# A change to a kernel

A Trainium2 kernel in raw Bass. Each change is traced through the code before it is run; then its result is given, and at the end why.

## The inputs

From the reference program:

~~~python
kernel_name = 'mk_adaln_d1_jaxref_r4_47b42b'
~~~

The reference program's inputs, by name, type and shape:

~~~text
L0_attn_input_: float32 [4, 512, 512]
L0_attn_in_proj_w: float32 [3136, 512]
L0_attn_conv1d_weight: float32 [2048, 1, 4]
L0_attn_conv1d_bias: float32 [2048]
L0_attn_z_bias: float32 [1024]
L0_attn_D: float32 [64]
L0_attn_out_proj_w: float32 [512, 1024]
L0_ffn_weight: float32 [512, 512]
L0_ffn_bias: float32 [512]
L0_c: float32 [4, 512]
L0_wmod: float32 [512, 3072]
~~~

## The kernel

This version passes the check below. Parts that the changes do not touch are left out, as marked.

~~~python
from contextlib import ExitStack
import concourse.bass as bass
from concourse import mybir
F32 = mybir.dt.float32
F32R = mybir.dt.float32r
ALU = mybir.AluOpType
ACT = mybir.ActivationFunctionType
P = 128
NB, L, D = 4, 512, 512
DI, NG, NS, NH = 1024, 8, 64, 64
HD = DI // NH
HG = NH // NG
# ... lines 13 to 20 left out
NT = 6
# ... lines 22 to 48 left out
def adaln_kernel(nc, x, w_in, conv_w, conv_b, z_bias, d_skip, w_out, w_ffn, b_ffn, cond, w_mod, out):
    with ExitStack() as ctx:
# ... lines 51 to 64 left out
        s.w_lo, s.w_place = overlaid(nc, ctx, "w_lo", [P, NT, KC, P])
# ... lines 66 to 74 left out
        s.w_hi, late = overlaid(nc, ctx, "w_hi", [P, NT, KC, P])
# ... lines 76 to 115 left out
    s.wabs, s.wdiag = s.att[:, 0, :], s.att[:, 1, :].rearrange("p (r n) -> p r n", r=4)
    s.wsta, s.wmv = sb("wsta", [P, 2, 6]), sb("wmv", [P, 2, 2])
    s.d_y = [sem(f"d_y{t}") for t in range(4)]
    s.d_x = [sem(f"d_x{t}") for t in range(4)]
    s.d_gate, s.d_bias = [sem(f"d_gate{b}") for b in range(NB)], sem("d_bias")
    s.w_abs, s.w_stats, s.w_mean, s.w_diag, s.w_step, s.w_sign, s.al_pe, s.al_done = (
        sem(n) for n in ("w_abs", "w_stats", "w_mean", "w_diag", "w_step", "w_sign", "al_pe", "al_done"))
def tile_rows(gp, t):
    if t < 2:
        return (2 * gp + t) * P
    if t < 4:
        return gp * P + (DI if t == 2 else DI + NG * NS)
    return (2 * gp + t - 4) * P + DI + 2 * NG * NS
def prologue(nc, s, x, w_in, conv_w, conv_b, z_bias, d_skip, cond, w_mod):
    with ExitStack() as ctx:
        def sb(name, shape, dt=F32):
            return ctx.enter_context(nc.sbuf_tensor("p_" + name, shape, dt))
        def sem(name):
            return ctx.enter_context(nc.semaphore("p_" + name))
        scT = sb("scT", [P, KC, NB])
        wm = sb("wm", [P, 2, KC, D])
        xt, xn = sb("xt", [P, 4, D]), sb("xn", [P, 2, D])
        st, mv, rstd = sb("st", [P, 2, 6]), sb("mv", [P, 2, 2]), sb("rstd", [P, 2, 2])
        half = sb("half", [P, 1])
        hf = sb("hf", [P, 2, L])
        stage = sb("stage", [R_ALL, 2 * HG * Q])
        lstage = sb("lstage", [R_ALL, 2 * U_TOK])
        wa_hi, wa_lo = sb("wa_hi", [P, KC, 192], F32R), sb("wa_lo", [P, KC, 192], F32R)
        wraw, wst = sb("wraw", [P, 2, D]), sb("wst", [P, 2, 2 * P])
        rows, rabs, rsg = sb("rows", [NB, 2, D]), sb("rabs", [NB, 2, D]), sb("rsg", [NB, 2, D])
        c4, th4, sc4 = rsg[:, 0, :], rabs[:, 0, :], rabs[:, 1, :]
        chunk_on = sb("chunk_on", [P, L])
        dcol = sb("dcol", [P, 1])
        R_, E_, DEN, SV, TT_, PL, DT, TMP = [sb(f"a{i}", [P, 2, L]) for i in range(8)]
        cde = sb("cde", [P, 2, NC])
        wa_raw = TMP[0:NH, 0, :]
        d_c, d_wa, d_small, d_scr, d_gate = sem("d_c"), sem("d_wa"), sem("d_small"), sem("d_scr"), sem("d_gate")
        d_x, d_wm, d_w = [sem(f"d_x{i}") for i in range(4)], [sem(f"d_wm{i}") for i in range(2)], [sem(f"d_w{i}") for i in range(2)]
        konst, kcopy = sem("konst"), sem("kcopy")
        sc_ready, sct_pe, sct_ready = sem("sc_ready"), sem("sct_pe"), sem("sct_ready")
        th_ready, mod_pe, mod_ready = sem("th_ready"), sem("mod_pe"), sem("mod_ready")
        gate_abs, gate_v, gate_ready = sem("gate_abs"), sem("gate_v"), sem("gate_ready")
        ln_bn, ln_st, ln_eps, ln_rs, ln_n = sem("ln_bn"), sem("ln_st"), sem("ln_eps"), sem("ln_rs"), sem("ln_n")
        t_pe, h_hi, h_act = sem("t_pe"), sem("h_hi"), sem("h_act")
        h_lo = [sem("h_lo_pool"), sem("h_lo_dve")]
        wa_pe, wa_act, wa_dve, gpc_half = sem("wa_pe"), sem("wa_act"), sem("wa_dve"), sem("gpc_half")
        wt_pe, w_act, w_pool = sem("wt_pe"), sem("w_act"), sem("w_pool")
        a_pe, we_pe, we_ev = sem("a_pe"), sem("we_pe"), sem("we_ev")
        a_exp, a_act, a_v, a_pool = ([sem(f"{n}{i}") for i in range(2)] for n in ("a_exp", "a_act", "a_v", "a_pool"))
        N_SMALL = 10 + 2
        A_SUM, A_END, A_LO, A_DD = 17, 18, 19, 21
        B_HI, B_EA, B_CD, B_WE, B_NEG = 1, 2, 3, 4, 5
        SEC = [1, 0, 4, 3, 2, 5]
        MOD, DTB, GATE, WB, WE = (s.bank[6], s.bank[2]), s.bank[0:2], s.bank[3:5], s.bank[5:7], (s.bank[7], s.bank[0])
        block = ctx.enter_context(nc.Block())
        @block.sync
        def _(sp):
            wmv = w_mod.rearrange("(k p) n -> p k n", p=P)
            xv = x.rearrange("b (t p) d -> (b t) p d", p=P)
            def load_x(i):
                if i >= 4:
                    sp.wait_ge(ln_n, i - 3)
                sp.dma_start(xt[:, i % 4, :], xv[i]).then_inc(d_x[i % 4], 16)
            def load_section(n):
                if n >= 2:
                    sp.wait_ge(mod_pe, n - 1)
                sp.dma_start(wm[:, n % 2, :, :], wmv[:, :, SEC[n] * D:(SEC[n] + 1) * D]).then_inc(d_wm[n % 2], 16)
            def load_weights(t):
                if t >= 2:
                    sp.wait_ge(wt_pe, 2 * (t - 2) + 2)
                sp.dma_start(wraw[:, t % 2, :], w_in[tile_rows(0, t):tile_rows(0, t) + P, :]).then_inc(d_w[t % 2], 16)
            sp.dma_start(c4, cond).then_inc(d_c, 16)
            load_section(0)
            load_x(0)
            load_x(1)
            load_section(1)
            load_x(2)
            load_x(3)
            sp.dma_start(wa_raw, w_in[2 * DI + 2 * NG * NS:, :]).then_inc(d_wa, 16)
            for i in range(4, 16):
# ... lines 196 to 205 stand in the diff
                sp.dma_start(s.dd_d[rows2, :], DEN[:, pb, :]).then_inc(d_scr, 16)
                sp.wait_ge(a_v[pb], A_LO)
                sp.dma_start(s.a_d[0, rows2, :], E_[:, pb, :]).then_inc(d_scr, 16)
                sp.dma_start(s.a_d[1, rows2, :], SV[:, pb, :]).then_inc(d_scr, 16)
                sp.wait_ge(a_act[pb], B_NEG)
                sp.dma_start(s.na_d[0, rows2, :], R_[:, pb, :]).then_inc(d_scr, 16)
                sp.wait_ge(a_pool[pb], 1)
                sp.dma_start(s.na_d[1, rows2, :], PL[:, pb, :]).then_inc(d_scr, 16)
                sp.dma_start(s.ea_d[rows2, :], TT_[:, pb, :]).then_inc(d_scr, 16)
                for q in range(2):
                    b = 2 * pb + q
                    with nc.allow_non_contiguous_dma(reason="a few decays per head"):
                        sp.dma_start(s.cd_d[:, b * NC:(b + 1) * NC], cde[64 * q:64 * q + 64, pb, :]).then_inc(d_scr, 16)
            sp.wait_ge(gate_ready, 2)
            sp.dma_start(s.g_d.rearrange("g b d -> b g d"), rows[:, :, :]).then_inc(d_gate, 16)
            sp.wait_ge(d_scr, 16 * 16)
            sp.wait_ge(d_gate, 16)
        @block.gpsimd
        def _(pool):
            pool.memset(half[:, :], -0.5).then_inc(konst, 1)
            pool.wait_ge(konst, 1)
            pool.memset(s.ident[:, :], 0.0).then_inc(konst, 1)
            pool.wait_ge(konst, 2)
            pool.affine_select(out=s.ident[:, :], in_=s.ident[:, :], compare_op=ALU.not_equal, fill=1.0,
                               base=0, pattern=[[-1, P]], channel_multiplier=1).then_inc(konst, 1)
            pool.wait_ge(konst, 3)
            pool.memset(wa_hi[:, :, :].bitcast(F32), 0.0).then_inc(konst, 1)
            pool.wait_ge(konst, 4)
            pool.memset(wa_lo[:, :, :].bitcast(F32), 0.0).then_inc(konst, 1)
            def low_part(n):
                b, k = n // KC, n % KC
                pool.wait_ge(h_act, n + 1)
                pool.tensor_tensor(s.h_lo[:, b, k, :], hf[:, n % 2, :], s.h_hi[:, b, k, :].bitcast(F32),
                                   ALU.subtract).then_inc(h_lo[0], 1)
            def decay_constants():
                pool.memset(stage[:, :], 0.0).then_inc(konst, 1)
                pool.wait_ge(konst, 6)
                pool.memset(lstage[0:64, :], 0.0).then_inc(konst, 1)
                pool.wait_ge(konst, 7)
                pool.memset(lstage[64:R_ALL, :], 1.0).then_inc(konst, 1)
                pool.wait_ge(konst, 8)
                pool.memset(chunk_on[:, :], 1.0).then_inc(konst, 1)
                mrow = stage[0:64, :].rearrange("p (h s) -> p h s", s=Q)
                pool.wait_ge(konst, 9)
                pool.affine_select(out=mrow, in_=mrow, compare_op=ALU.is_ge, fill=-BIG,
                                   base=0, pattern=[[0, 2 * HG], [1, Q]], channel_multiplier=-1).then_inc(konst, 1)
                lrow = lstage[0:64, :].rearrange("p (r z) -> p r z", z=Q)
                pool.wait_ge(konst, 10)
                pool.affine_select(out=lrow, in_=lrow, compare_op=ALU.not_equal, fill=1.0,
                                   base=0, pattern=[[0, 4], [-1, Q]], channel_multiplier=1).then_inc(konst, 1)
                drow = stage[64:80, :].rearrange("p (q h s) -> p q h s", q=2, h=HG)
                pool.wait_ge(konst, 11)
                pool.affine_select(out=drow, in_=drow, compare_op=ALU.not_equal, fill=1.0,
                                   base=0, pattern=[[0, 2], [-1, HG], [0, Q]], channel_multiplier=1).then_inc(konst, 1)
                pool.wait_ge(konst, 12)
                pool.affine_select(out=drow, in_=drow, compare_op=ALU.not_equal, fill=1.0,
                                   base=-HG, pattern=[[0, 2], [-1, HG], [0, Q]], channel_multiplier=1).then_inc(konst, 1)
                ones = lstage[64:R_ALL, :].rearrange("p (q c z) -> p q c z", q=2, c=2)
                even, odd = ones[:, :, 0, :], ones[:, :, 1, :]
                pool.wait_ge(konst, 13)
                pool.affine_select(out=even, in_=even, compare_op=ALU.is_ge, fill=0.0,
                                   base=17, pattern=[[0, 2], [0, Q]], channel_multiplier=-1).then_inc(konst, 1)
                pool.wait_ge(konst, 14)
                pool.affine_select(out=odd, in_=odd, compare_op=ALU.is_ge, fill=0.0,
                                   base=-18, pattern=[[0, 2], [0, Q]], channel_multiplier=1).then_inc(konst, 1)
                cmv = chunk_on[:, :].rearrange("p (c q) -> p c q", q=Q)
                pool.wait_ge(konst, 15)
                pool.affine_select(out=cmv, in_=cmv, compare_op=ALU.not_equal, fill=0.0,
                                   base=0, pattern=[[0, NC], [1, Q]], channel_multiplier=0).then_inc(konst, 1)
            for i in range(16 + 5):
                if i < 16:
                    pool.wait_ge(ln_st, i + 1)
                    if i >= 2:
                        pool.wait_ge(ln_n, i - 1)
                    pool.tensor_scalar(rstd[:, i % 2, 0:1], mv[:, i % 2, 1:2], EPS, None, ALU.add).then_inc(ln_eps, 1)
                    pool.wait_ge(ln_eps, i + 1)
                    pool.tensor_tensor(rstd[:, i % 2, 1:2], rstd[:, i % 2, 0:1], half[:, :], ALU.pow).then_inc(ln_rs, 1)
                if i >= 5 and i % 2 == 1:
                    low_part(i - 5)
            pool.wait_ge(konst, 5)
# ... lines 286 to 290 left out
            def weights(n):
                t, w = n // 2, slice(2 * (n % 2), 2 * (n % 2) + 2)
                pool.wait_ge(w_act, n + 1)
                pool.tensor_tensor(s.w_lo[:, t, w, :], wst[:, n % 2, :].rearrange("p (k r) -> p k r", k=2),
                                   s.w_hi[:, t, w, :].bitcast(F32), ALU.subtract).then_inc(w_pool, 1)
            for pb in range(2):
                for n in range(NT * pb, NT * pb + NT):
                    weights(n)
# ... lines 299 to 416 left out
                link(pb, dve.reciprocal(den, dt))
                linked(pb)
                link(pb, dve.tensor_scalar(den, den, dcol[:, 0:1], None, ALU.mult))
                assert done[pb] == A_DD
            modulation(2)
            modulation(3)
            dve.wait_ge(gate_abs, 2)
            for n in range(2):
                dve.tensor_scalar(rsg[:, n, :], GATE[n][0:NB, :], 0.0, 2.0, ALU.is_ge, ALU.mult).then_inc(gate_v, 1)
            dve.wait_ge(gate_v, 2)
            dve.tensor_scalar(rsg[:, :, :], rsg[:, :, :], -1.0, None, ALU.add).then_inc(gate_v, 1)
            dve.tensor_scalar(rabs[:, :, :], rabs[:, :, :], 0.25, None, ALU.max).then_inc(gate_v, 1)
            dve.wait_ge(gate_v, 4)
            for n in range(2):
                dve.tensor_tensor(rows[:, n, :], rsg[:, n, :], rabs[:, n, :], ALU.mult).then_inc(gate_ready, 1)
        @block.scalar
        def _(act):
            cwv = conv_w.rearrange("(g p) o k -> p g (o k)", p=P)
            cbv = conv_b.rearrange("(g p o) -> p g o", p=P, o=1)
            zbv = z_bias.rearrange("(g p o) -> p g o", p=P, o=1)
            dv = d_skip.rearrange("(h o) -> h o", o=1)
            act.wait_ge(d_c, 16)
            act.activation(th4, c4, ACT.Tanh, scale=0.5).then_inc(th_ready, 1)
            with nc.allow_non_contiguous_dma(reason="small vectors laid out by partition"):
                for t in range(4):
                    n = slice(t, 8, 2) if t < 2 else slice(4 * t, 4 * t + 4)
                    o = t * (KS + 1)
                    act.dma_start(s.gpc[:, :, o:o + KS], cwv[:, n, :]).then_inc(d_small, 16)
                    act.dma_start(s.gpc[:, :, o + KS:o + KS + 1], cbv[:, n, :]).then_inc(d_small, 16)
                for t in range(2):
                    act.dma_start(s.gpc[:, :, 20 + t:21 + t], zbv[:, t:8:2, :]).then_inc(d_small, 16)
                act.dma_start(dcol[0:64, :], dv).then_inc(d_small, 16)
                act.dma_start(dcol[64:128, :], dv).then_inc(d_small, 16)
            act.wait_ge(konst, 5)
            act.wait_ge(wa_pe, 1)
            act.activation(wa_hi[:, :, 64:128], s.bank[5][:, 0:KC * NH].rearrange("p (k h) -> p k h", k=KC),
                           ACT.Copy).then_inc(wa_act, 1)
            act.wait_ge(mod_ready, 2)
            def make_h(n):
                b, k = n // KC, n % KC
                act.wait_ge(t_pe, 4 * b + 4)
                scale, bias = s.mod_t[:, 0, k, b:b + 1], s.mod_t[:, 1, k, b:b + 1]
                act.activation(s.h_hi[:, b, k, :], s.bank[4 * (b % 2) + k][:, :], ACT.Identity, scale=scale, bias=bias).then_inc(h_hi, 1)
                if n >= 2:
                    act.wait_ge(h_lo[n % 2], n // 2)
                act.activation(hf[:, n % 2, :], s.bank[4 * (b % 2) + k][:, :], ACT.Identity, scale=scale, bias=bias).then_inc(h_act, 1)
            def softplus_inputs(pb):
                act.wait_ge(a_v[pb], 1)
                act.activation(E_[:, pb, :], DTB[pb][:, :], ACT.Abs).then_inc(a_exp[pb], 1)
                act.wait_ge(a_exp[pb], 1)
                act.activation(E_[:, pb, :], E_[:, pb, :], ACT.Exp, scale=-1.0).then_inc(a_exp[pb], 1)
            def decays(pb):
                act.wait_ge(a_v[pb], A_SUM)
                act.activation(E_[:, pb, :].bitcast(F32R), PL[:, pb, :], ACT.Copy).then_inc(a_act[pb], 1)
                act.activation(TT_[:, pb, :], PL[:, pb, :], ACT.Exp).then_inc(a_act[pb], 1)
                act.activation(cde[:, pb, :], PL[:, pb, :].rearrange("p (c q) -> p c q", q=Q)[:, :, Q - 1], ACT.Exp)\
                   .then_inc(a_act[pb], 1)
                act.wait_ge(a_v[pb], A_END)
                act.activation(TMP[:, pb, :], TMP[:, pb, :], ACT.Exp).then_inc(a_act[pb], 1)
                act.wait_ge(a_act[pb], B_HI)
                act.activation(R_[:, pb, :], E_[:, pb, :], ACT.Copy, scale=-1.0).then_inc(a_act[pb], 1)
            def end_decays(pb):
                act.wait_ge(we_pe, pb + 1)
                for i in range(UPS):
                    act.activation(s.wend[:, :, 2 * pb:2 * pb + 2, i, :],
                                   WE[pb][:, i * P:(i + 1) * P].rearrange("p (q g h) -> p g q h", q=2, g=GP),
                                   ACT.Copy).then_inc(we_ev, 1)
            def weights(n):
                t, hh = n // 2, n % 2
                act.wait_ge(wt_pe, n + 1)
                act.activation(s.w_hi[:, t, 2 * hh:2 * hh + 2, :],
                               WB[hh][:, 0:2 * P].rearrange("p (k r) -> p k r", k=2), ACT.Copy)
                if n >= 2:
                    act.wait_ge(w_pool, n - 1)
                act.activation(wst[:, hh, :], WB[hh][:, 0:2 * P], ACT.Copy).then_inc(w_act, 1)
            for n in range(16):
                make_h(n)
            softplus_inputs(0)
            softplus_inputs(1)
            act.wait_ge(konst, 16)
# ... lines 497 to 506 stand in the diff
                act.wait_ge(mod_pe, 5 + n)
                act.activation(rabs[:, n, :], GATE[n][0:NB, :], ACT.Abs).then_inc(gate_abs, 1)
        @block.tensor
        def _(pe):
            pe.wait_ge(sc_ready, 1)
            pe.wait_ge(konst, 3)
            for k in range(KC):
                ins = pe.transpose(s.bank[4][:, k * NB:(k + 1) * NB], sc4[:, k * P:(k + 1) * P], s.ident[0:NB, 0:NB])
            ins.then_inc(sct_pe, 1)
            def section(n):
                pe.wait_ge(d_wm[n % 2], 16 * (n // 2 + 1))
                if n >= 2:
                    pe.wait_ge(mod_ready, 2)
                for m in range(KC):
                    for k in range(KC):
                        ins = pe.matmul(MOD[n // 2][:, (n * KC + m) * NB:(n * KC + m + 1) * NB],
                                        wm[:, n % 2, k, m * P:(m + 1) * P], scT[:, k, :],
                                        start=(k == 0), stop=(k == KC - 1))
                ins.then_inc(mod_pe, 1)
            def turn(i):
                b = i // 4
                pe.wait_ge(ln_n, i + 1)
                if i == 4:
                    pe.wait_ge(mod_ready, 2)
                    pe.wait_ge(wa_dve, 1)
                if b >= 2 and i % 4 == 0:
                    pe.wait_ge(h_act, 4 * (b - 1))
                for k in range(KC):
                    ins = pe.transpose(s.bank[4 * (b % 2) + k][:, (i % 4) * P:(i % 4 + 1) * P], xn[:, i % 2, k * P:(k + 1) * P],
                                       s.ident[:, :])
                ins.then_inc(t_pe, 1)
            def dt_inputs(pb):
                pe.wait_ge(wa_dve, 1)
                for i in range(2):
                    pe.wait_ge(h_lo[i], 4 * pb + 4)
                n = 0
                for q in range(2):
                    b, w = 2 * pb + q, slice(64 - 64 * q, 192 - 64 * q)
                    for k in range(KC):
                        for wt, h in ((wa_hi, s.h_hi), (wa_hi, s.h_lo), (wa_lo, s.h_hi)):
                            ins = pe.matmul(DTB[pb][:, :], wt[:, k, w], h[:, b, k, :],
                                            start=(n == 0), stop=(n == 23))
                            n += 1
                ins.then_inc(a_pe, 1)
            def end_decays(pb):
                pe.wait_ge(a_act[pb], B_WE)
                for i in range(UPS):
                    ins = pe.transpose(WE[pb][:, i * P:(i + 1) * P], TMP[:, pb, i * P:(i + 1) * P], s.ident[:, :])
                ins.then_inc(we_pe, 1)
            pe.wait_ge(sct_ready, 1)
            section(0)
            section(1)
            pe.wait_ge(d_wa, 16)
            for k in range(KC):
                ins = pe.transpose(s.bank[5][:, k * NH:(k + 1) * NH], wa_raw[:, k * P:(k + 1) * P],
                                   s.ident[0:NH, 0:NH])
            ins.then_inc(wa_pe, 1)
            for i in range(4):
                turn(i)
            for i in range(4, 16):
                turn(i)
            pe.wait_ge(h_act, 12)
            dt_inputs(0)
            dt_inputs(1)
# ... lines 571 to 577 stand in the diff
                    pe.wait_ge(w_act, n - 1)
                for k in range(2):
# ... lines 580 to 591 stand in the diff
    pre = [(0, 0), (0, 1), (0, 2), (0, 3)]
    places = [(1, 0), (1, 1), (1, 2)]
    for n in range(STEPS - 1):
        places += [(n + 1, 3), (n, 5), (n + 2, 0), (n, 4), (n + 2, 1), (n + 2, 2)]
    places += [(STEPS - 1, 5), (STEPS - 1, 4)]
    order, at, end = list(pre), {}, {}
    for p, (n, t) in enumerate(places):
        if n >= STEPS:
            continue
        for part in range(2):
            half = 2 * p + part
            slot = 4 * (half // 3) + 1 + half % 3
            at[slot] = (len(order), part)
        end[len(order)] = slot
        order.append((n, t))
    return order, at, end
TILES, PART_AT, TILE_END = tile_order()
TILE_NO = {nt: k for k, nt in enumerate(TILES)}
CONVS = [sum(t < 4 for _, t in TILES[:k]) for k in range(len(TILES) + 1)]
CONV_LAG = {0: 1, 1: 2, 2: 1, 3: 2}
TANH_LAG = {0: 3, 1: 4, 2: 3, 3: 4, 4: 2, 5: 2}
SILU_LAG = {0: 4, 1: 4, 2: 4, 3: 5, 4: 2, 5: 3}
def due(slot, lag):
    return [k for k, end in TILE_END.items() if TILES[k][1] in lag and end + lag[TILES[k][1]] == slot + 8]
W_ORDER = [0, 1, 2, 3, 5, 4]
W_AT = {16 + 15: 0, 32: 1, 35: 2, 36: 3, 39: 4, 40: 5, 43: 6, 44: 7, 59: 8, 60: 9, 63: 10, 64: 11}
NWP, NWO, NWF = 12 * (GP - 1), 16, 8
OUT_UNIT = 50
def piece_at(slot):
    gp, r = slot // 64, slot % 64
    if r == 0 and gp > 0:
        return (gp - 1) * 12 + 11
    if r in W_AT and gp < GP - 1:
        return gp * 12 + W_AT[r]
    j = (slot - 4 * OUT_UNIT - 3) // 4 * 2 + (slot % 4 == 0)
    if slot >= 4 * OUT_UNIT + 3 and slot % 4 in (3, 0) and j < NWO + NWF:
        return NWP + j
    return None
TAIL_AT = {246: (0, 0), 247: (0, 1), 249: (0, 2), 250: (0, 3), 251: (1, 0), 253: (1, 1), 254: (1, 2), 255: (1, 3)}
def main_part(nc, s, outer, x, w_in, w_out, w_ffn, b_ffn):
    with ExitStack() as ctx:
        def sb(name, shape, dt=F32):
            return ctx.enter_context(nc.sbuf_tensor("m_" + name, shape, dt))
        def sem(name):
            return outer.enter_context(nc.semaphore("m_" + name))
        m_ = Shared()
        xs, Bt = sb("xs", [P, 2, 2, L]), sb("Bt", [P, 2, L])
        Ct = sb("Ct", [P, 2, 2, L])
        cv = sb("cv", [P, 3, L])
        wraw = sb("wraw", [P, 2, D])
        wst = sb("wst", [P, 2, 2 * P])
        cd = sb("cd", [P, GP, HG, NB * NC])
        ea, dd = sb("ea", [P, 2, 2, L]), sb("dd", [P, 2, L])
        gate = sb("gate", [P, 2, L])
        M = sb("M", [P, 2, 2, HG * Q])
        Xp = sb("Xp", [P, 2, 2 * HG, 32])
        Xw = sb("Xw", [P, 2, HG * HD])
        BTs = sb("BTs", [P, P])
        S, S1 = sb("S", [P, 4, HG * HD]), sb("S1", [P, 2, HG * HD])
        y1 = sb("y1", [P, 2, 2, L])
        t1 = sb("t1", [P, 2, L])
        A, DB, XT, GB, YS = s.bank[0:3], s.bank[3], s.bank[4], s.bank[5], s.pair
        cd_ready, zeroed = sem("cd_ready"), sem("zeroed")
        rl_ready, ea_ready, wraw_ready = ([sem(f"{n}{i}") for i in range(2)] for n in ("rl_ready", "ea_ready", "wraw_ready"))
        dd_ready = sem("dd_ready")
        in_done, lin_done, tap_done, conv_done, tanh_done, silu_done = (
            sem(n) for n in ("in_done", "lin_done", "tap_done", "conv_done", "tanh_done", "silu_done"))
        d_done, exp_done, xt_done, xp_done, xw_done, bt_done, bt_read, g_done, m_done = (
            sem(n) for n in ("d_done", "exp_done", "xt_done", "xp_done", "xw_done", "bt_done", "bt_read", "g_done", "m_done"))
        yd_done, st_done, yo_done, s_part, s_new, yo_scaled, y1_done = (
            sem(n) for n in ("yd_done", "st_done", "yo_done", "s_part", "s_new", "yo_scaled", "y1_done"))
        t1_done, t2_done, y_out, y_stored = (sem(n) for n in ("t1_done", "t2_done", "y_out", "y_stored"))
        w_pe, w_copied, w_lo_done = sem("w_pe"), sem("w_copied"), sem("w_lo_done")
        ones_ready = sem("ones_ready")
        LAST = STEPS - 1
        NP = NWP + NWO + NWF
        m_.in_done, m_.silu_done, m_.exp_done, m_.m_done, m_.yd_done, m_.xt_done, m_.t1_done = (
            in_done, silu_done, exp_done, m_done, yd_done, xt_done, t1_done)
        m_.g_done, m_.yo_done, m_.y_out, m_.y_stored, m_.w_lo_done, m_.w_copied, m_.d_done = (
            g_done, yo_done, y_out, y_stored, w_lo_done, w_copied, d_done)
# ... lines 672 to 691 left out
        def sync(sp, tail):
# ... lines 693 to 720 left out
            def load_weights(gp, i):
                t = W_ORDER[i]
                src = w_x[gp, t] if t < 2 else w_bc[t - 2, gp] if t < 4 else w_z[gp, t - 4]
                if gp > 1 or i >= 2:
                    sp.wait_ge(w_pe, (gp - 1) * 12 + 2 * (i - 2) + 2)
                sp.dma_start(wraw[:, i % 2, :], src).then_inc(wraw_ready[i % 2], 16)
# ... lines 727 to 741 left out
            for v in range(-2, NU):
# ... lines 743 to 753 left out
                if v >= 0 and n // NB < GP - 1:
                    gp, b = n // NB, n % NB
                    if (b, i) == (0, 3):
                        load_weights(gp + 1, 0)
                        load_weights(gp + 1, 1)
                    if (b, i) in ((2, 0), (2, 1), (2, 2), (2, 3)):
                        load_weights(gp + 1, i + 2)
# ... lines 761 to 782 left out
        def tensor(pe, tail):
# ... lines 784 to 856 left out
            def weights(i):
                raw, half = i // 2, i % 2
                if half == 0:
                    pe.wait_ge(wraw_ready[raw % 2], 16 * (raw // 2 + 1))
                    if i >= NWP + NWO:
                        pe.wait_ge(s.w_sign, (i - NWP - NWO) // 2 + 1)
                wait(pe, w_copied, i)
                for k in range(2):
                    ins = pe.transpose(XT[:, k * P:(k + 1) * P], wraw[:, raw % 2, (2 * half + k) * P:(2 * half + k + 1) * P],
                                       s.ident[:, :])
                ins.then_inc(w_pe, 1)
# ... lines 868 to 877 left out
            for v in range(-2, NU):
                u = v + 2
                for sl in range(4):
# ... lines 881 to 902 left out
                    if v >= 0 and piece_at(slot) is not None:
                        if sl == 3:
                            pe.wait_ge(xp_done, u + 1)
                        weights(piece_at(slot))
# ... lines 907 to 910 left out
        def scalar(act, tail):
# ... lines 912 to 938 left out
            def weights(i):
                half = i % 2
                turned = XT[:, 0:256].rearrange("p (k r) -> p k r", k=2)
                act.wait_ge(w_pe, i + 1)
                if i >= NWP + NWO:
                    act.wait_ge(in_done, TILE_NO[LAST - 1, 4] + 1)
                    act.activation(s.sign[:, 2 * half:2 * half + 2, rows_of(i)], turned, ACT.Copy).then_inc(w_copied, 1)
                    return
                wait(act, w_lo_done, i - 1)
                act.activation(high_of(i), turned, ACT.Copy)
                act.activation(wst[:, half, :], XT[:, 0:256], ACT.Copy).then_inc(w_copied, 1)
# ... lines 950 to 962 left out
            for v in range(-2, NU):
                u = v + 2
                for sl in range(4):
                    slot = 4 * v + sl
                    if slot >= 1 and piece_at(slot - 1) is not None:
                        weights(piece_at(slot - 1))
                    for k in due(slot, {t: 1 for t in range(NT)}):
# ... lines 970 to 1432 left out
~~~

## The check

Each version is built for the chip and then run in the instruction-level simulator with its race detector on. The run must end, and the outputs must be finite and agree with the reference within bounds. A version can fail by a data race, a semaphore race, a deadlock, NaN or inf, wrong values, a read of memory that it has not written, or a refusal by the build. The simulator fills memory that was never written with NaN and refuses most reads of bytes that still belong to an earlier tile.

## Change 1, to the kernel above

~~~diff
--- before.py
+++ after.py
@@ -196,10 +196,12 @@
                 load_x(i)
             load_section(2)
             load_section(3)
-            for t in range(NT):
+            for t in range(4):
                 load_weights(t)
             load_section(4)
             load_section(5)
+            for t in range(4, NT):
+                load_weights(t)
             for pb in range(2):
                 rows2 = slice(pb * P, pb * P + P)
                 sp.wait_ge(a_v[pb], A_DD)
@@ -497,10 +499,12 @@
             for i in range(2):
                 act.activation(s.R[:, i, :, :].rearrange("p q n -> p (q n)"), stage[:, :], ACT.Copy).then_inc(kcopy, 1)
                 act.activation(s.Lm[:, i, :, :].rearrange("p q n -> p (q n)"), lstage[:, :], ACT.Copy).then_inc(kcopy, 1)
-            for n in range(2 * NT):
+            for n in range(4):
                 weights(n)
             decays(0)
             decays(1)
+            for n in range(4, 2 * NT):
+                weights(n)
             end_decays(0)
             end_decays(1)
             for n in range(2):
@@ -571,7 +575,7 @@
             section(2)
             section(3)
             pe.wait_ge(h_act, 16)
-            for n in range(2 * NT):
+            def weights(n):
                 t, hh = n // 2, n % 2
                 pe.wait_ge(d_w[t % 2], 16 * (t // 2 + 1))
                 if n >= 2:
@@ -580,12 +584,16 @@
                     ins = pe.transpose(WB[hh][:, k * P:(k + 1) * P],
                                        wraw[:, t % 2, (2 * hh + k) * P:(2 * hh + k + 1) * P], s.ident[:, :])
                 ins.then_inc(wt_pe, 1)
+            for n in range(4):
+                weights(n)
             for n in range(2):
                 pe.wait_ge(d_wm[n], 48)
                 for k in range(KC):
                     ins = pe.matmul(GATE[n][0:NB, :], scT[:, k, :], wm[:, n, k, :],
                                     start=(k == 0), stop=(k == KC - 1))
                 ins.then_inc(mod_pe, 1)
+            for n in range(4, 2 * NT):
+                weights(n)
             for pb in range(2):
                 end_decays(pb)
 def tile_order():
~~~

### Trace

1. The hunks in order.
 - Sync: six `load_weights` become t=0..3, then sections 4 and 5, then t=4,5. It touches `wraw`, `wm`, `d_w`, `d_wm`, `wt_pe` and `mod_pe`.
 - Scalar: twelve `weights(n)` become n=0..3, then `decays(0)`, `decays(1)`, then n=4..11. It touches `WB` (banks 5, 6), `wst`, `w_act`, `w_pool`, `a_v`, `a_act`, `E_`, `TT_`, `TMP`, `R_` and `cde`.
 - Tensor, first hunk: the loop header becomes `def weights(n):`.
 - Tensor, second hunk: n=0..3 run, then the two gate matmul groups (banks 3, 4), then n=4..11.

2. Sync against tensor, front half. `load_weights(t)` waits `wt_pe >= 2 * (t - 2) + 2`: t=2 needs 2 and t=3 needs 4. Tensor gives exactly 4 from n=0..3 before it reaches the gates. Those four use raw tiles 0 and 1, loaded without a wait, with `d_w[0] >= 16` and `d_w[1] >= 16`. So Sync passes t=3 and reaches section 4.

3. Sections 4 and 5. `sp.wait_ge(mod_pe, n - 1)` needs 3 and 4. Tensor's sections 0..3 give 1..4 before `h_act >= 16`. The load into `wm[0]` therefore follows the last read of section 2, and that into `wm[1]` the last read of section 3. The gates wait `d_wm[n] >= 48`: buffer 0 holds sections 0, 2, 4 and buffer 1 holds 1, 3, 5, so each reaches 48 only at its third load. Neither load needs more than `wt_pe` 4. Had five tiles been placed first, t=4 would need 6 and the gates would never run; with four there is no cycle.

4. Back half. Sync t=4 needs `wt_pe >= 6`, which is n=4,5, and those read raw tile 2 under `d_w[0] >= 32`, already issued. t=5 needs 8, given by n=6,7 with `d_w[1] >= 32`. n=8 waits `d_w[0] >= 48` and n=11 `d_w[1] >= 48`; both loads are then possible. Each `wraw` buffer is overwritten only after both halves have been turned.

5. Does splitting the Scalar loop starve Tensor? n=2 and n=3 wait `w_act >= 1` and 2. After the gates n=4 waits 3 and n=5 waits 4, met by Scalar's first four. n=6 waits 5, which comes only after `decays(1)`. Scalar in `decays` waits `a_v[pb] >= 17` and 18. The dt products come from `dt_inputs(0)` and `dt_inputs(1)`, issued by Tensor before the weights, and `softplus_inputs` come earlier on Scalar. `konst` reaches 16 in Pool's constants; Scalar's own `act.wait_ge(konst, 16)` precedes all the weights. No printed input of that chain comes from weights 4..11.

6. Does Pool close a cycle? Pool runs n=0..3, then waits `w_act >= 5`, held behind `decays(1)`. Scalar n=2, 3 need `w_pool` 1, 2. Scalar n=4 needs 3, and Pool has given 4. Lines 299 onward hold Pool's `a_pool` work. Could a decay-dependent part sit between Pool's n=5 and n=6? In the earlier version Scalar n=8 waits `w_pool >= 7` before any decay, so such a part would have hung it; any such part must come after the loop. The remaining question is whether Vector waits for `a_pool` before it reaches 18 for pb=1. The printed user of `a_pool` is Sync, after all loads. Vector's middle lines are left out, so that edge cannot be fully closed.

7. Transfer buffers. Scalar writes `wst[hh]` after `w_pool >= n - 1`: for n=4, Pool has read n=2 from buffer 0; for n=11 it needs 10, the read of n=9. Pool reads after `w_act >= n + 1`. Bank `WB[hh]` is rewritten by Tensor after `w_act >= n - 1`, which is the second read of piece n-2. The unsignalled `w_hi` copy precedes the signalled one in Scalar's queue, which the Trainium skill calls strict FIFO. Inserting decays between n=3 and n=4 changes none of these counts.

8. Do the decays lose an order formerly given by `w_pool >= 10` and `wt_pe >= 12`? They write `E_`, `TT_`, `cde`, `TMP` and `R_`. `TMP[0:NH,0]` was also `wa_raw`, read by Tensor before `wa_pe`, and Scalar waited `wa_pe >= 1`. `PL` is read under `a_v >= 17`, `TMP` under 18. The copy into `R_` keeps `a_act >= B_HI` = 1. The a_act order is still 1 high, 2 exp, 3 `cde`, 4 `TMP`, 5 negated, matching `B_WE = 4` and `B_NEG = 5`. Pool's printed work up to there touches `wst`, `w_hi`, `w_lo` and staging, none of them a decay output.

9. PSUM. The gates now run before weights 4..11 and have lost the wait `w_act >= 10`. They write banks 3 and 4. Both held turned rows read by `make_h`, and `pe.wait_ge(h_act, 16)` stands before the first weight, covering both reads of every piece. Scalar may meanwhile read 5 and 6, and Vector 0, 1 or 2: different banks, so no collision. Each gate group starts with `start=(k == 0)`, and the weight transposes in 5 and 6 cannot clear its bits. The gate banks are not rewritten by n=4..11.

10. Gate readers. Scalar's Abs waits `mod_pe >= 5 + n`, which is 5 and 6. Tensor gives sections 1..4, gates 5 and 6, in the same sequence as before. Vector reads the banks only after `gate_abs >= 2`, so the two readers do not overlap. `rabs` is written at the same late place.

11. End decays. Tensor waits `a_act[pb] >= 4` and writes bank 7, then bank 0. Bank 7's last reader is under `h_act >= 16`. Bank 0 was `DTB[0]`: Scalar's Abs on it precedes `a_act[0]` in its queue, and end_decays(0) has already waited for `a_act[0] >= 4`, which follows `a_v[0] >= 18`. Weights 4..11 come before both on Tensor and Scalar alike, so `we_pe` and `w_act` do not cross.

12. The new function. `weights(n)` in Tensor assigns `t`, `hh` and `ins` locally and increments `wt_pe` inside; calls 0..3 and 4..11 make twelve. The gate loops set their own `ins`. Scalar and Pool have separate functions of that name. There is no new operand or allocation.

13. Weighing. Every printed count is met, and no buffer loses its guard. The riskiest access is the earlier gate write to banks 3 and 4, closed by `pe.wait_ge(h_act, 16)`. The riskiest wait is Scalar's `a_v[1]` before weight 4, resting partly on left-out Vector lines. The forecast is a pass, with a deadlock there as the remaining chance.

Verdict before the run: it passes the check (chance of passing: 88 in 100).

### Result

The version passed the check. It also gave the right result on a Trainium2 chip.

## Why change 1 passed

A near version deadlocked:

~~~text
DeadlockException: Deadlock detected!
simulate(): machine quiescent with 63 timeline(s) still parked — deadlock:
  core 0 I-276: parked on SemWait { wait: SyncWait { sync_type: semaphore, id: 139, ant_name: Some("p_w_act"), wait_mode: sem_ge_imm, wait_value: Some(5), wait_reg: None }, receive_overhead_ns: 35 }
  core 0 I-555: parked on SemWait { wait: SyncWait { sync_type: semaphore, id: 121, ant_name: Some("p_gate_abs"), wait_mode: sem_ge_imm, wait_value: Some(2), wait_reg: None }, receive_overhead_ns: 7 }
[cut]
~~~

From that version to this one:

~~~diff
--- before.py
+++ after.py
@@ -197,8 +197,10 @@
             load_section(2)
             load_section(3)
-            for t in range(NT):
+            for t in range(4):
                 load_weights(t)
             load_section(4)
             load_section(5)
+            for t in range(4, NT):
+                load_weights(t)
             for pb in range(2):
                 rows2 = slice(pb * P, pb * P + P)
~~~

The place that could most easily have broken is a ring between Sync and Tensor. Tensor now stops after `for n in range(4): weights(n)`, with `wt_pe` at 4, and its gate products wait `pe.wait_ge(d_wm[n], 48)`. The third load into each `wm` buffer is section 4 or 5. Sync must therefore issue both before any weight load that needs `wt_pe` above 4.

`for t in range(4): load_weights(t)` needs at most `2 * (3 - 2) + 2` = 4. Tiles 4 and 5, which need 6 and 8, follow the sections.

The near version kept `range(NT)` ahead of the sections. By the code, Sync stops at t=4 on `wt_pe >= 6`, section 4 is never issued, and Tensor never gets `d_wm[0] >= 48`.

The message fits. `p_w_act` at 5 is likely Pool's `pool.wait_ge(w_act, n + 1)` at n=4, since Scalar gets no fifth transposed piece. `p_gate_abs` at 2 is likely Vector's `dve.wait_ge(gate_abs, 2)`. Both are downstream; the cut message does not print the Sync or Tensor waits.

The deciding rule comes from the code: an engine's stream reaches its waits in order, so a load must not be queued behind a wait that the load's consumer satisfies only after it has used that load.

The trace in hindsight. The forecast was right. Step 3 decided it, with step 2 for the counts: it set `wt_pe` 4 against the gates' `d_wm` 48 and said that with five tiles first "t=4 would need 6 and the gates would never run", which the near version's deadlock bears out. Step 6 rested on left-out Vector lines for an `a_pool` wait before `a_v[1]` reaches 18; the pass settles that no deadlock arises there. Step 11 leaves the Vector reads of bank 0 unprinted; the checked run reported no race on it.

To carry over. When one engine's loop is split around work that needs a DMA, recount every wait ahead of that DMA in the issuing queue against the increments the consumer has given by the split. Here tile t=3 needs exactly the 4 available and t=4 needs 6.
